# First raw Bass version of the DLRM tower: one-hot and gathered embeddings, per-sample Gram matrices, pair packing and a three-layer MLP

A Trainium2 kernel in raw Bass, reviewed for correctness before it was run.

## The reference

~~~python
import numpy as np
import jax
import jax.numpy as jnp
def _softmax(x, axis=-1):
    return jax.nn.softmax(x, axis=axis)
def _gelu(x):
    return jax.nn.gelu(x, approximate=True)
def _silu(x):
    return jax.nn.silu(x)
def _sigmoid(x):
    return jax.nn.sigmoid(x)
def _layernorm(x, axis=-1, eps=1e-05):
    m = jnp.mean(x, axis=axis, keepdims=True)
    v = jnp.var(x, axis=axis, keepdims=True)
    return (x - m) / jnp.sqrt(v + eps)
def _scatter_add(tgt, idx, src, axis=0):
    return tgt.at[idx].add(src)
def _segment_sum(src, seg, n):
    return jax.ops.segment_sum(src, seg, n)
kernel_name = 'mk_dlrm_tower_d1_rec_r8_b4df61'
def setup_inputs(seed: int=0):
    np.random.seed(seed)
    _w = jnp.asarray
    def _rec_inputs():
        import jax
        import jax.numpy as jnp
        _tk = jax.random.key(seed)
        ids = jnp.stack([jax.random.randint(jax.random.fold_in(_tk, 200 + f), (512,), 0, v, jnp.int32) for f, v in enumerate([1000, 125000, 1250, 1250, 12500, 1250, 12500, 12500, 12500, 1250, 1250, 1250, 1000, 1000, 12500, 1250, 12500, 12500, 1250, 1250, 12500, 1250, 1000, 1250, 1250, 1250])], axis=1)
        tbl_0 = 0.05 * jax.random.normal(jax.random.fold_in(_tk, 500 + 0), (1000, 128), jnp.float32)
        tbl_1 = 0.05 * jax.random.normal(jax.random.fold_in(_tk, 500 + 1), (125000, 128), jnp.float32)
        tbl_2 = 0.05 * jax.random.normal(jax.random.fold_in(_tk, 500 + 2), (1250, 128), jnp.float32)
        tbl_3 = 0.05 * jax.random.normal(jax.random.fold_in(_tk, 500 + 3), (1250, 128), jnp.float32)
        tbl_4 = 0.05 * jax.random.normal(jax.random.fold_in(_tk, 500 + 4), (12500, 128), jnp.float32)
        tbl_5 = 0.05 * jax.random.normal(jax.random.fold_in(_tk, 500 + 5), (1250, 128), jnp.float32)
        tbl_6 = 0.05 * jax.random.normal(jax.random.fold_in(_tk, 500 + 6), (12500, 128), jnp.float32)
        tbl_7 = 0.05 * jax.random.normal(jax.random.fold_in(_tk, 500 + 7), (12500, 128), jnp.float32)
        tbl_8 = 0.05 * jax.random.normal(jax.random.fold_in(_tk, 500 + 8), (12500, 128), jnp.float32)
        tbl_9 = 0.05 * jax.random.normal(jax.random.fold_in(_tk, 500 + 9), (1250, 128), jnp.float32)
        tbl_10 = 0.05 * jax.random.normal(jax.random.fold_in(_tk, 500 + 10), (1250, 128), jnp.float32)
        tbl_11 = 0.05 * jax.random.normal(jax.random.fold_in(_tk, 500 + 11), (1250, 128), jnp.float32)
        tbl_12 = 0.05 * jax.random.normal(jax.random.fold_in(_tk, 500 + 12), (1000, 128), jnp.float32)
        tbl_13 = 0.05 * jax.random.normal(jax.random.fold_in(_tk, 500 + 13), (1000, 128), jnp.float32)
        tbl_14 = 0.05 * jax.random.normal(jax.random.fold_in(_tk, 500 + 14), (12500, 128), jnp.float32)
        tbl_15 = 0.05 * jax.random.normal(jax.random.fold_in(_tk, 500 + 15), (1250, 128), jnp.float32)
        tbl_16 = 0.05 * jax.random.normal(jax.random.fold_in(_tk, 500 + 16), (12500, 128), jnp.float32)
        tbl_17 = 0.05 * jax.random.normal(jax.random.fold_in(_tk, 500 + 17), (12500, 128), jnp.float32)
        tbl_18 = 0.05 * jax.random.normal(jax.random.fold_in(_tk, 500 + 18), (1250, 128), jnp.float32)
        tbl_19 = 0.05 * jax.random.normal(jax.random.fold_in(_tk, 500 + 19), (1250, 128), jnp.float32)
        tbl_20 = 0.05 * jax.random.normal(jax.random.fold_in(_tk, 500 + 20), (12500, 128), jnp.float32)
        tbl_21 = 0.05 * jax.random.normal(jax.random.fold_in(_tk, 500 + 21), (1250, 128), jnp.float32)
        tbl_22 = 0.05 * jax.random.normal(jax.random.fold_in(_tk, 500 + 22), (1000, 128), jnp.float32)
        tbl_23 = 0.05 * jax.random.normal(jax.random.fold_in(_tk, 500 + 23), (1250, 128), jnp.float32)
        tbl_24 = 0.05 * jax.random.normal(jax.random.fold_in(_tk, 500 + 24), (1250, 128), jnp.float32)
        tbl_25 = 0.05 * jax.random.normal(jax.random.fold_in(_tk, 500 + 25), (1250, 128), jnp.float32)
        _rk = jax.random.fold_in(_tk, 7)
        r_dense_features = -0.000520686 + 1.00062 * jax.random.normal(jax.random.fold_in(_rk, 101), (512, 128), jnp.float32)
        W_top1 = 0.0405887 * jax.random.normal(jax.random.fold_in(_tk, 801), (607, 512), jnp.float32)
        W_top2 = 0.0441942 * jax.random.normal(jax.random.fold_in(_tk, 802), (512, 256), jnp.float32)
        W_top3 = 0.0625 * jax.random.normal(jax.random.fold_in(_tk, 803), (256, 1), jnp.float32)
        b_top1 = jnp.zeros((512,), jnp.float32)
        b_top2 = jnp.zeros((256,), jnp.float32)
        return (r_dense_features, ids, tbl_0, tbl_1, tbl_2, tbl_3, tbl_4, tbl_5, tbl_6, tbl_7, tbl_8, tbl_9, tbl_10, tbl_11, tbl_12, tbl_13, tbl_14, tbl_15, tbl_16, tbl_17, tbl_18, tbl_19, tbl_20, tbl_21, tbl_22, tbl_23, tbl_24, tbl_25, W_top1, b_top1, W_top2, b_top2, W_top3)
    r_dense_features, ids, tbl_0, tbl_1, tbl_2, tbl_3, tbl_4, tbl_5, tbl_6, tbl_7, tbl_8, tbl_9, tbl_10, tbl_11, tbl_12, tbl_13, tbl_14, tbl_15, tbl_16, tbl_17, tbl_18, tbl_19, tbl_20, tbl_21, tbl_22, tbl_23, tbl_24, tbl_25, W_top1, b_top1, W_top2, b_top2, W_top3 = _rec_inputs()
    def _L0_rec_setup():
        import jax, jax.numpy as jnp
        import numpy as np
        B, F, D = (2048, 26, 128)
        key = jax.random.key(seed)
        k1, k2 = jax.random.split(key)
        dense_features = jax.random.normal(k1, (B, D), dtype=jnp.float32)
        sparse_values = jax.random.normal(k2, (B, F, D), dtype=jnp.float32)
        return {'dense_features': dense_features, 'sparse_values': sparse_values}
    _L0_rec_all = _L0_rec_setup()
    _L0_rec_in = {k: v for k, v in _L0_rec_all.items() if k in ()}
    del _L0_rec_all
    return {'r_dense_features': r_dense_features, 'ids': ids, 'tbl_0': tbl_0, 'tbl_1': tbl_1, 'tbl_2': tbl_2, 'tbl_3': tbl_3, 'tbl_4': tbl_4, 'tbl_5': tbl_5, 'tbl_6': tbl_6, 'tbl_7': tbl_7, 'tbl_8': tbl_8, 'tbl_9': tbl_9, 'tbl_10': tbl_10, 'tbl_11': tbl_11, 'tbl_12': tbl_12, 'tbl_13': tbl_13, 'tbl_14': tbl_14, 'tbl_15': tbl_15, 'tbl_16': tbl_16, 'tbl_17': tbl_17, 'tbl_18': tbl_18, 'tbl_19': tbl_19, 'tbl_20': tbl_20, 'tbl_21': tbl_21, 'tbl_22': tbl_22, 'tbl_23': tbl_23, 'tbl_24': tbl_24, 'tbl_25': tbl_25, 'W_top1': W_top1, 'b_top1': b_top1, 'W_top2': W_top2, 'b_top2': b_top2, 'W_top3': W_top3}
def reference(r_dense_features, ids, tbl_0, tbl_1, tbl_2, tbl_3, tbl_4, tbl_5, tbl_6, tbl_7, tbl_8, tbl_9, tbl_10, tbl_11, tbl_12, tbl_13, tbl_14, tbl_15, tbl_16, tbl_17, tbl_18, tbl_19, tbl_20, tbl_21, tbl_22, tbl_23, tbl_24, tbl_25, W_top1, b_top1, W_top2, b_top2, W_top3):
    import jax
    import jax.numpy as jnp
    def _L0_rec_ref(dense_features, sparse_values):
        import jax, jax.numpy as jnp
        import numpy as np
        B, F, D = (2048, 26, 128)
        sd = jnp.einsum('bfd,bd->bf', sparse_values, dense_features)
        ss = jnp.einsum('bfd,bgd->bfg', sparse_values, sparse_values)
        iu, ju = jnp.triu_indices(F, k=1)
        pairs = ss[:, iu, ju]
        return jnp.concatenate([dense_features, sd, pairs], axis=1)
    e = jnp.stack([tbl_0[ids[:, 0]], tbl_1[ids[:, 1]], tbl_2[ids[:, 2]], tbl_3[ids[:, 3]], tbl_4[ids[:, 4]], tbl_5[ids[:, 5]], tbl_6[ids[:, 6]], tbl_7[ids[:, 7]], tbl_8[ids[:, 8]], tbl_9[ids[:, 9]], tbl_10[ids[:, 10]], tbl_11[ids[:, 11]], tbl_12[ids[:, 12]], tbl_13[ids[:, 13]], tbl_14[ids[:, 14]], tbl_15[ids[:, 15]], tbl_16[ids[:, 16]], tbl_17[ids[:, 17]], tbl_18[ids[:, 18]], tbl_19[ids[:, 19]], tbl_20[ids[:, 20]], tbl_21[ids[:, 21]], tbl_22[ids[:, 22]], tbl_23[ids[:, 23]], tbl_24[ids[:, 24]], tbl_25[ids[:, 25]]], axis=1)
    z = _L0_rec_ref(r_dense_features, e)
    z = z.reshape(z.shape[0], -1)
    h = jnp.concatenate([z, r_dense_features], axis=1)
    h = jnp.maximum(h @ W_top1 + b_top1, 0.0)
    h = jnp.maximum(h @ W_top2 + b_top2, 0.0)
    y = h @ W_top3
    return y
_drawn_inputs = setup_inputs
def setup_inputs(seed=0):
    import zlib
    import numpy as np
    out = dict(_drawn_inputs(seed))
    spreads = {'b_top1': (0.0, 0.1), 'b_top2': (0.0, 0.1)}
    factors = {}
    for name, (base, spread) in spreads.items():
        noise = np.random.default_rng([zlib.crc32(name.encode()), seed]).standard_normal(out[name].shape)
        drawn = base * np.exp(spread * noise) if base else spread * noise
        out[name] = jnp.asarray(drawn.astype(out[name].dtype))
    for name, factor in factors.items():
        out[name] = (out[name] * factor).astype(out[name].dtype)
    return out
~~~

## The kernel

A first version; none has passed the check yet.

The kernel builds a feature-by-sample tensor `et`. Six small tables come from one-hot matmuls, and twenty features come from indirect gathers followed by TensorE transposes. For each 128-sample tile it forms one 27-column Gram matrix per sample in 32-partition slots, turns them with a VectorE 32x32 block transpose and packs the 351 upper-triangle pairs. The MLP then runs with features on partitions, and the two dense blocks of `W_top1` are summed once into `w1s`. All ordering is by hand-written semaphores over a shared `JOBS` list.

~~~python
import concourse.bass as bass
from concourse import mybir
from contextlib import ExitStack
def dlrm_tower(nc, dense_t, ids, ids_t, tables, w1, b1_t, w2, b2_t, w3_t, out):
    fp32 = mybir.dt.float32
    i32 = mybir.dt.int32
    ALU = mybir.AluOpType
    ACT = mybir.ActivationFunctionType
    P = 128
    D, B = dense_t.shape
    F = len(tables)
    N = F + 1
    SLOT = 32
    TILES = B // P
    H1, H2 = w2.shape
    H1B, H2B = H1 // P, H2 // P
    PAIRS = N * (N - 1) // 2
    KC = 3
    KP = PAIRS // KC
    PAIR0 = [g * (N - 1) - g * (g - 1) // 2 for g in range(N)]
    HALF = SLOT // 2
    BY_PRODUCT = [f for f in (0, 12, 13, 22, 23, 24) if tables[f].shape[0] <= 10 * P]
    GATHERED = [f for f in range(F) if f not in BY_PRODUCT]
    GROUP = 4
    GROUPS = [GATHERED[i:i + GROUP] for i in range(0, len(GATHERED), GROUP)]
    NG = len(GROUPS)
    def full(f):
        return tables[f].shape[0] // P
    def chunks(f):
        rows = tables[f].shape[0]
        return [P] * full(f) + ([rows % P] if rows % P else [])
    MAXC = max(len(chunks(f)) for f in BY_PRODUCT)
    SIZES = sorted({tables[f].shape[0] for f in BY_PRODUCT})
    TBUF = 3
    OBUF = 8
    JBUF = 3
    JOBS = []
    flips = [(t, g) for t in range(TILES) for g in range(NG)]
    for n in range(len(BY_PRODUCT)):
        JOBS.append(("product", n, None))
        for _ in range(2):
            JOBS.append(("flip", *flips.pop(0)))
    for t in range(TILES):
        while flips and flips[0][0] <= t:
            JOBS.append(("flip", *flips.pop(0)))
        for stage in ("gram", "turn", "layer1", "layer2", "layer3"):
            JOBS.append((stage, t, None))
    COLUMN_JOBS = [j for j in JOBS if j[0] in ("product", "flip")]
    def column_jobs_for(t):
        return 1 + max(n for n, j in enumerate(COLUMN_JOBS) if j[0] == "product" or j[1] <= t)
    def runs(group):
        found = []
        for i, f in enumerate(group):
            if found and found[-1][1] + found[-1][2] == f:
                found[-1][2] += 1
            else:
                found.append([i, f, 1])
        return found
    with ExitStack() as ctx:
        def sb(name, shape, dt=fp32):
            return ctx.enter_context(nc.sbuf_tensor(name, shape, dt))
        def ps(name, shape):
            return ctx.enter_context(nc.psum_tensor(name, shape, fp32))
        def sem(name):
            return ctx.enter_context(nc.semaphore(name))
        index = sb("index", [P, TILES, F], i32)
        id_row = sb("id_row", [P, len(BY_PRODUCT), B], i32)
        row_of = {s: sb(f"row_of_{s}", [P, MAXC]) for s in SIZES}
        table = sb("table", [P, TBUF, MAXC, D])
        onehot = sb("onehot", [P, OBUF, B])
        rows = sb("rows", [P, TILES, len(GATHERED), D])
        et = sb("et", [P, B, SLOT])
        dense = sb("dense", [P, B])
        ident = sb("ident", [P, P])
        w1d = sb("w1d", [P, 2, H1])
        w1s = sb("w1s", [P, H1])
        w1p = sb("w1p", [KP, KC, H1])
        w2s = sb("w2s", [P, H1B, H2])
        w3s = sb("w3s", [P, H2B])
        b1s = sb("b1s", [P, H1B])
        b2s = sb("b2s", [P, H2B])
        gram_t = sb("gram_t", [P, F, SLOT])
        pairs = sb("pairs", [P, PAIRS])
        pairs_t = sb("pairs_t", [KP, KC, P])
        h1 = sb("h1", [P, H1B, P])
        h2 = sb("h2", [P, H2B, P])
        y = sb("y", [1, B])
        job_ps = ps("job_ps", [P, JBUF, 512])
        gram_ps = ps("gram_ps", [P, 2, 512])
        z_ps = ps("z_ps", [P, 512])
        h1_ps = ps("h1_ps", [P, 2, 512])
        index_loaded = sem("index_loaded")
        id_row_loaded = [sem(f"id_row_loaded_{n}") for n in range(len(BY_PRODUCT))]
        table_loaded = [sem(f"table_loaded_{n}") for n in range(len(BY_PRODUCT))]
        dense_loaded = sem("dense_loaded")
        w1d_loaded = sem("w1d_loaded")
        w1p_loaded = sem("w1p_loaded")
        w2_loaded = sem("w2_loaded")
        small_loaded = sem("small_loaded")
        gathered = [[sem(f"gathered_{t}_{g}") for g in range(NG)] for t in range(TILES)]
        ident_zeroed = sem("ident_zeroed")
        ident_ready = sem("ident_ready")
        row_of_ready = sem("row_of_ready")
        pad_zeroed = sem("pad_zeroed")
        dense_placed = sem("dense_placed")
        w1_summed = sem("w1_summed")
        onehot_ready = sem("onehot_ready")
        onehot_used = sem("onehot_used")
        flip_done = sem("flip_done")
        job_drained = sem("job_drained")
        gram_done = sem("gram_done")
        gram_turned = sem("gram_turned")
        pairs_packed = sem("pairs_packed")
        pairs_turned = sem("pairs_turned")
        pairs_t_ready = sem("pairs_t_ready")
        h1_done = sem("h1_done")
        h1_ready = sem("h1_ready")
        h2_done = sem("h2_done")
        h2_ready = sem("h2_ready")
        y_done = sem("y_done")
        y_ready = sem("y_ready")
        stored = sem("stored")
        def chunks_before(n):
            return sum(len(chunks(f)) for f in BY_PRODUCT[:n])
        block = ctx.enter_context(nc.Block())
        @block.sync
        def _(sp):
            sp.dma_start(index[:], ids.rearrange("(t p) f -> p t f", p=P)).then_inc(index_loaded, 16)
            for n, f in enumerate(BY_PRODUCT):
                sp.dma_start(id_row[:, n, :], ids_t[f:f + 1, :].to_broadcast([P, B])).then_inc(id_row_loaded[n], 16)
                if n >= TBUF:
                    sp.wait_ge(onehot_used, chunks_before(n - TBUF + 1))
                c, rest = full(f), tables[f].shape[0] % P
                sp.dma_start(table[:, n % TBUF, 0:c, :],
                             tables[f][0:c * P, :].rearrange("(p c) d -> p c d", c=c)).then_inc(table_loaded[n], 16)
                if rest:
                    sp.dma_start(table[0:rest, n % TBUF, c, :], tables[f][c * P:c * P + rest, :])\
                      .then_inc(table_loaded[n], 16)
            sp.wait_ge(y_ready, TILES)
            sp.dma_start(out.rearrange("b a -> a b"), y[:]).then_inc(stored, 16)
            sp.wait_ge(stored, 16)
        @block.gpsimd
        def _(pool):
            nc.gpsimd.memset(ident[:], 0.0).then_inc(ident_zeroed, 1)
            for s in SIZES:
                c = s // P
                nc.gpsimd.iota(row_of[s][:, 0:c], [[1, c]], base=0, channel_multiplier=c,
                               allow_small_or_imprecise_dtypes=True).then_inc(row_of_ready, 1)
                nc.gpsimd.iota(row_of[s][:, c:c + 1], [[0, 1]], base=c * P, channel_multiplier=1,
                               allow_small_or_imprecise_dtypes=True).then_inc(row_of_ready, 1)
            pool.wait_ge(ident_zeroed, 1)
            nc.gpsimd.affine_select(out=ident[:], in_=ident[:], compare_op=ALU.not_equal, fill=1.0, base=0,
                                    pattern=[[-1, P]], channel_multiplier=1).then_inc(ident_ready, 1)
            pool.wait_ge(index_loaded, 16)
            for t in range(TILES):
                for g, group in enumerate(GROUPS):
                    for i, f in enumerate(group):
                        nc.gpsimd.indirect_dma_start(
                            rows[:, t, g * GROUP + i, :], None, tables[f],
                            bass.IndirectOffsetOnAxis(index[:, t, f:f + 1], 0)).then_inc(gathered[t][g], 16)
        @block.vector
        def _(dve):
            nc.vector.memset(et[:, :, N:SLOT], 0.0).then_inc(pad_zeroed, 1)
            dve.wait_ge(row_of_ready, 2 * len(SIZES))
            done = [0]
            def make_onehots(n, f):
                dve.wait_ge(id_row_loaded[n], 16)
                for c, k in enumerate(chunks(f)):
                    if done[0] >= OBUF:
                        dve.wait_ge(onehot_used, done[0] - OBUF + 1)
                    nc.vector.tensor_scalar(onehot[0:k, done[0] % OBUF, :], id_row[0:k, n, :],
                                            row_of[tables[f].shape[0]][0:k, c:c + 1], None,
                                            ALU.is_equal).then_inc(onehot_ready, 1)
                    done[0] += 1
            def pack_pairs(t):
                dve.wait_ge(gram_done, t + 1)
                if t:
                    dve.wait_ge(pairs_packed, F * t)
                nc.vector.transpose(
                    gram_t[:].rearrange("p g (k i) -> p g k i", k=2),
                    gram_ps[:, :, 0:HALF * N].rearrange("p k (i g) -> p g k i", g=N)[:, 0:F])\
                    .then_inc(gram_turned, 1)
                dve.wait_ge(gram_turned, t + 1)
                if t:
                    dve.wait_ge(pairs_turned, t)
                for g in range(F):
                    nc.vector.tensor_copy(pairs[:, PAIR0[g]:PAIR0[g] + F - g],
                                          gram_t[:, g, g + 1:N]).then_inc(pairs_packed, 1)
            for kind, a, b in JOBS:
                if kind == "product":
                    make_onehots(a, BY_PRODUCT[a])
                    if a == 0:
                        dve.wait_ge(w1d_loaded, 32)
                        nc.vector.tensor_tensor(w1s[:], w1d[:, 0, :], w1d[:, 1, :], ALU.add).then_inc(w1_summed, 1)
                elif kind == "gram":
                    pack_pairs(a)
        @block.scalar
        def _(act):
            act.dma_start(dense[:], dense_t).then_inc(dense_loaded, 16)
            act.dma_start(w1d[:, 0, :], w1[0:P, :]).then_inc(w1d_loaded, 16)
            act.dma_start(w1d[:, 1, :], w1[P + PAIRS:, :]).then_inc(w1d_loaded, 16)
            act.dma_start(w1p[:], w1[P:P + PAIRS, :].rearrange("(c p) n -> p c n", p=KP)).then_inc(w1p_loaded, 16)
            act.dma_start(w2s[:], w2.rearrange("(c p) n -> p c n", p=P)).then_inc(w2_loaded, 16)
            act.dma_start(b1s[:], b1_t).then_inc(small_loaded, 16)
            act.dma_start(b2s[:], b2_t).then_inc(small_loaded, 16)
            act.dma_start(w3s[:], w3_t).then_inc(small_loaded, 16)
            act.wait_ge(dense_loaded, 16)
            nc.scalar.activation(et[:, :, 0], dense[:], ACT.Copy).then_inc(dense_placed, 1)
            drained = 0
            for kind, a, b in JOBS:
                if kind == "product":
                    act.wait_ge(onehot_used, chunks_before(a + 1))
                    nc.scalar.activation(et[:, :, BY_PRODUCT[a] + 1], job_ps[:, drained % JBUF, :],
                                         ACT.Copy).then_inc(job_drained, 1)
                    drained += 1
                elif kind == "flip":
                    act.wait_ge(flip_done, NG * a + b + 1)
                    found = runs(GROUPS[b])
                    for i, f, k in found:
                        copy = nc.scalar.activation(
                            et[:, a * P:(a + 1) * P, f + 1:f + 1 + k].rearrange("p b f -> p f b"),
                            job_ps[:, drained % JBUF, i * P:(i + k) * P].rearrange("p (f b) -> p f b", b=P),
                            ACT.Copy)
                    copy.then_inc(job_drained, 1)
                    drained += 1
                elif kind == "turn":
                    act.wait_ge(pairs_turned, a + 1)
                    if a:
                        act.wait_ge(h1_done, 2 * a)
                    nc.scalar.activation(pairs_t[:].rearrange("p c b -> p (c b)"), z_ps[0:KP, 0:KC * P],
                                         ACT.Copy).then_inc(pairs_t_ready, 1)
                elif kind == "layer1":
                    if a == 0:
                        act.wait_ge(small_loaded, 48)
                    else:
                        act.wait_ge(h2_done, a)
                    for m in range(H1B):
                        act.wait_ge(h1_done, 2 * a + m // 2 + 1)
                        nc.scalar.activation(h1[:, m, :], h1_ps[:, m // 2, (m % 2) * P:(m % 2 + 1) * P],
                                             ACT.Relu, bias=b1s[:, m:m + 1]).then_inc(h1_ready, 1)
                elif kind == "layer2":
                    act.wait_ge(h2_done, a + 1)
                    if a:
                        act.wait_ge(y_done, a)
                    for m in range(H2B):
                        nc.scalar.activation(h2[:, m, :], z_ps[:, m * P:(m + 1) * P], ACT.Relu,
                                             bias=b2s[:, m:m + 1]).then_inc(h2_ready, 1)
                elif kind == "layer3":
                    act.wait_ge(y_done, a + 1)
                    nc.scalar.activation(y[:, a * P:(a + 1) * P], h1_ps[0:1, 0, 0:P], ACT.Copy)\
                      .then_inc(y_ready, 1)
        @block.tensor
        def _(pe):
            pe.wait_ge(ident_ready, 1)
            jobs = 0
            for kind, a, b in JOBS:
                if kind in ("product", "flip"):
                    bank = jobs % JBUF
                    if jobs >= JBUF:
                        pe.wait_ge(job_drained, jobs - JBUF + 1)
                    jobs += 1
                if kind == "product":
                    rest = tables[BY_PRODUCT[a]].shape[0] % P
                    pe.wait_ge(table_loaded[a], 32 if rest else 16)
                    sizes = chunks(BY_PRODUCT[a])
                    for c, k in enumerate(sizes):
                        used = chunks_before(a) + c
                        pe.wait_ge(onehot_ready, used + 1)
                        nc.tensor.matmul(job_ps[:, bank, :], table[0:k, a % TBUF, c, :],
                                         onehot[0:k, used % OBUF, :], start=c == 0,
                                         stop=c == len(sizes) - 1).then_inc(onehot_used, 1)
                elif kind == "flip":
                    pe.wait_ge(gathered[a][b], 16 * len(GROUPS[b]))
                    for i in range(len(GROUPS[b])):
                        flip = nc.tensor.transpose(job_ps[:, bank, i * P:(i + 1) * P],
                                                   rows[:, a, b * GROUP + i, :], ident[:])
                    flip.then_inc(flip_done, 1)
                elif kind == "gram":
                    pe.wait_ge(job_drained, column_jobs_for(a))
                    if a == 0:
                        pe.wait_ge(dense_placed, 1)
                        pe.wait_ge(pad_zeroed, 1)
                    else:
                        pe.wait_ge(gram_turned, a)
                    for q in range(P // SLOT):
                        for i in range(SLOT):
                            e = et[:, a * P + q * SLOT + i, :]
                            o = (i % HALF) * N
                            gram = nc.tensor.matmul(gram_ps[q * SLOT:(q + 1) * SLOT, i // HALF, o:o + N],
                                                    e, e[:, 0:N], start=True, stop=True)
                    gram.then_inc(gram_done, 1)
                elif kind == "turn":
                    if a:
                        pe.wait_ge(h2_ready, H2B * a)
                    for c in range(KC):
                        pe.wait_ge(pairs_packed, F * a + sum(PAIR0[g] < (c + 1) * KP for g in range(F)))
                        turn = nc.tensor.transpose(z_ps[0:KP, c * P:(c + 1) * P],
                                                   pairs[:, c * KP:(c + 1) * KP], ident[:])
                    turn.then_inc(pairs_turned, 1)
                elif kind == "layer1":
                    if a == 0:
                        pe.wait_ge(w1_summed, 1)
                        pe.wait_ge(dense_loaded, 16)
                        pe.wait_ge(w1p_loaded, 16)
                    else:
                        pe.wait_ge(y_ready, a)
                    for m in range(H1B):
                        o = h1_ps[:, m // 2, (m % 2) * P:(m % 2 + 1) * P]
                        nc.tensor.matmul(o, w1s[:, m * P:(m + 1) * P], dense[:, a * P:(a + 1) * P],
                                         start=True, stop=False)
                        if m == 0:
                            pe.wait_ge(pairs_t_ready, a + 1)
                        for c in range(KC):
                            layer = nc.tensor.matmul(o, w1p[:, c, m * P:(m + 1) * P], pairs_t[:, c, :],
                                                     start=False, stop=c == KC - 1)
                        if m % 2:
                            layer.then_inc(h1_done, 1)
                elif kind == "layer2":
                    if a == 0:
                        pe.wait_ge(w2_loaded, 16)
                    for m in range(H2B):
                        for c in range(H1B):
                            if m == 0:
                                pe.wait_ge(h1_ready, H1B * a + c + 1)
                            layer = nc.tensor.matmul(z_ps[:, m * P:(m + 1) * P], w2s[:, c, m * P:(m + 1) * P],
                                                     h1[:, c, :], start=c == 0, stop=c == H1B - 1)
                    layer.then_inc(h2_done, 1)
                else:
                    pe.wait_ge(h2_ready, H2B * (a + 1))
                    if a == 0:
                        pe.wait_ge(small_loaded, 48)
                    for c in range(H2B):
                        layer = nc.tensor.matmul(h1_ps[0:1, 0, 0:P], w3s[:, c:c + 1], h2[:, c, :],
                                                 start=c == 0, stop=c == H2B - 1)
                    layer.then_inc(y_done, 1)
def kernel(**inputs):
    import numpy as np
    import concourse.bacc as bacc
    from concourse.bass_utils import run_bass_kernel_spmd
    def columns(v):
        return v.reshape(-1, 128).T
    given = {
        "dense_t": np.asarray(inputs["r_dense_features"]).T,
        "ids": np.asarray(inputs["ids"]),
        "ids_t": np.asarray(inputs["ids"]).T,
        **{f"tbl_{f}": np.asarray(inputs[f"tbl_{f}"]) for f in range(26)},
        "w1": np.asarray(inputs["W_top1"]),
        "b1_t": columns(np.asarray(inputs["b_top1"])),
        "w2": np.asarray(inputs["W_top2"]),
        "b2_t": columns(np.asarray(inputs["b_top2"])),
        "w3_t": columns(np.asarray(inputs["W_top3"])),
    }
    nc = bacc.Bacc("TRN2", target_bir_lowering=False, num_devices=1)
    arrays, aps = {}, {}
    for name, array in given.items():
        arrays[name] = np.ascontiguousarray(array)
        aps[name] = nc.dram_tensor(name, arrays[name].shape, mybir.dt.from_np(arrays[name].dtype),
                                   kind="ExternalInput").ap()
    out = nc.dram_tensor("out", (512, 1), mybir.dt.float32, kind="ExternalOutput").ap()
    dlrm_tower(nc, aps["dense_t"], aps["ids"], aps["ids_t"], [aps[f"tbl_{f}"] for f in range(26)],
               aps["w1"], aps["b1_t"], aps["w2"], aps["b2_t"], aps["w3_t"], out)
    return run_bass_kernel_spmd(nc, [arrays], core_ids=[0]).results[0]["out"]
~~~

## The check

The check is the build for the chip, then a run in the instruction-level simulator with its race detector on. The run must end, and the outputs must be finite and agree with the reference within bounds. The ways it can end:

A. it passes
B. a data race: two accesses to the same memory (SBUF, PSUM or DRAM) that nothing orders, a PSUM bank conflict among them
C. a semaphore race: a wait that different increments can meet, or an increment or clear that is not ordered with a wait and can change what the wait sees
D. deadlock or hang: instructions wait on each other for ever, whether the build finds the cycle, the simulator stops, or the run times out
E. NaN or inf turns up in an output or on the way
F. wrong values: finite, but they differ from the reference by more than the check allows
G. a read of memory that was never written or still holds another tile's data, or an access out of bounds
H. the build refuses the kernel: no space, an operand or instruction that the hardware rules do not allow, or a check of the builder such as low-precision accumulation
I. the chip stops the program with an error

## The review, before the run

**Space.** SBUF adds up to about 181,400 bytes per partition, the largest being `et` at 65,536 and `rows` at 40,960. That is below the roughly 208 KiB usable. PSUM takes 3+2+1+2 = 8 banks exactly. About 60 semaphores are used.

**Job banks.** Job j waits `job_drained >= j-2`, so job j-3, the last user of bank j%3, has been read. ScalarE adds one per job. For a flip with two runs ([9,10,11,14] and [19,20,21,25]) only the last copy increments, which relies on ScalarE's in-order queue. `flip_done` reaches `NG*a+b+1` in JOBS order. Every flip group has four members, so all 512 columns are written.

**One-hots and tables.** Chunk counts are 8,8,8,8,10,10. `onehot_used` rises once per matmul. Slot reuse waits `done-7`, and table reuse waits `chunks_before(n-2)`: 8, 16, 24. Both are exact. `row_of` holds p*c+j, matching the `"(p c) d -> p c d"` load, and the remainder column holds c*128+p over 104 or 98 partitions. The two DMAs on `table_loaded` are awaited as a total of 32. IDs below 1250 compare exactly in fp32.

**et.** `column_jobs_for` gives 16, 16, 21, 26, so all six products and the tile's flips are drained before its Gram. Later flips write other sample ranges. The pad memset and slot 0 are disjoint columns, and both are awaited before the first Gram.

**Gram.** Sample q*32+i goes to quadrant q, bank i//16, columns (i%16)*27. The largest end is 432. `start=True` clears bits, not data, over its bank and quadrant, and nothing accumulates there. The next Gram waits `gram_turned >= a`.

**VectorE turn.** The input streams as (g,k,i), 32 values per g, so a block transpose puts sample k*16+i on the partition and slot m on the free axis. Then `gram_t[b,g,m]` is the wanted product, and all source words are written because the slot pads are zero. The read after write waits on `gram_turned`. Overwriting `gram_t` waits `pairs_packed >= 26t`, and overwriting `pairs` waits `pairs_turned >= t`.

**Pairs.** `PAIR0` runs 0, 26, 51, ..., 350. g=0 gives the dense products and the rest follow triu order. Transpose chunk 0 waits for g=0..4, which cover columns 0..119, while the next copy begins at 120. The later chunks follow the same count.

**z_ps and h1_ps.** `turn` waits `h2_ready >= 2a`. Layer 2 follows `pairs_t_ready`. Layer 1 for a>0 waits `y_ready >= a`, and layer 3 follows all four `h1_ready` increments. `h1_done` rises once per finished bank, so ScalarE reads bank 0 while TensorE writes bank 1. Accumulation groups sharing a bank run one after another. `pairs_t`, `h1` and `h2` are rewritten only after `h1_done >= 2a`, `h2_done >= a` and `y_done >= a`.

**Progress.** SP, Pool, VectorE, ScalarE and TensorE all follow the JOBS order. No wait depends on an instruction behind it in its own queue, directly or through another engine. `y_ready` reaches 4 before the store.

**Layout and numerics.** `W_top1` splits as 128+351+128 = 607, and `w1p` rows are c*117+p. The bias columns match the output blocks. All matmuls are fp32.

**Least trust.** The `nc.vector.transpose` call has three free dimensions (26,2,16), an element step of 27 and a source across two banks. The arithmetic is right if blocks are cut from the element stream. A builder that wants 32 in the last dimension would refuse it, and a different blocking would give wrong values. The second doubt is Gram outputs starting at partition 96 with no tile position passed. The Trainium skill's "TensorE: Matmul & The Clock Gate" lists 96 as a legal start and takes the column tile from the output's start partition, so this should build.

Chances: A 0.64, B 0.06, C 0.02, D 0.03, E 0.02, F 0.06, G 0.02, H 0.14, I 0.01.

Forecast: A

## The result

The version passed the check.

## Why

The version passed the build, the simulator run and the race detector. No earlier try and no run with a part left out is shown, so each broken variant below is reasoned from the code and marked not run.

**Columns of `et` before the first Gram.** ScalarE fills `et` by jobs, and TensorE waits `pe.wait_ge(job_drained, column_jobs_for(a))`. The first 18 column jobs are six products at positions 0, 3, 6, 9, 12 and 15, each followed by two flips. Tile 0's flips sit at 1, 2, 4, 5 and 7. Because `column_jobs_for` also counts every product, the first wait is 16. Counting tile 0's flips alone would give 8, and the product at 15 (table 24) would not be ordered before the Gram (not run). The products at 9 and 12 would still be ordered, because TensorE's bank wait for column job 17 already needs `job_drained` at 15.

**Remainder chunks.** Tables of 1000 and 1250 rows leave 104 and 98 rows. The load writes only `table[0:rest, n % TBUF, c, :]`, and both matmul operands stop there, as `table[0:k, a % TBUF, c, :]` and `onehot[0:k, used % OBUF, :]`. Taking all 128 rows would bring in table rows that the remainder load never wrote (not run).

**Gram placement.** `o = (i % HALF) * N` with bank `i // HALF` ends at column 432. Thirty-two samples side by side need 864 columns, and sample 18 would run past 512, so one bank would not do (not run). The next tile's Gram waits `pe.wait_ge(gram_turned, a)`, so VectorE has finished with both banks first.

**The VectorE turn.** The source view is (g, k, i), with 32 samples for each g. The pass shows that the builder accepts this strided view over two banks. The values agree with the reference, so in the simulator the blocks are cut from the element stream. The copies that follow wait `dve.wait_ge(gram_turned, t + 1)` although the same engine wrote `gram_t`. The Trainium skill's "VectorE: DVE Perf Modes" says that engine's drain alone does not make such a read safe.

**Packed pairs.** Chunk 0 of the turn reads columns 0 to 116. `PAIR0` starts 0, 26, 51, 75, 98, 120, so `sum(PAIR0[g] < (c + 1) * KP for g in range(F))` gives 5, and those five copies cover columns 0 to 119. A count of 4 would leave columns 98 to 116 unordered against TensorE's read (not run). VectorE repacks `pairs` only after `dve.wait_ge(pairs_turned, t)`.

**Shared PSUM banks.** `z_ps` holds the turned pairs and then layer 2. TensorE waits `pairs_t_ready` within layer 1 before layer 2 writes, and `h2_ready` at `H2B * a` before the next turn. `h1_ps` holds layer 1 and then layer 3. Layer 2 waits for all four `h1_ready` increments, and the next layer 1 waits `pe.wait_ge(y_ready, a)`. `h1_done` rises only at odd m, when a whole bank is finished, so ScalarE does not read a bank that TensorE is still writing.

**DMA counts.** Where several DMAs share a semaphore, the wait is for the full sum: 32 on `w1d_loaded`, 48 on `small_loaded`, `16 * len(GROUPS[b])` on `gathered`. No partial count is trusted.

**Not settled.** One pass does not show which waits are needed and which only repeat an order that already holds. It gives no error margin and no timing.

## On a chip

No run on a chip is shown. The Trainium skill's "PSUM — Partial Sum Buffer" says that two engines in one bank and quadrant at once raise an error and can return wrong data; the code's semaphores keep the engines apart, but only the simulator has confirmed it. The strided VectorE transpose across two banks is likewise confirmed only there.

## The review in hindsight

The forecast was right. The step that decided it was counting waits with real numbers: `column_jobs_for` as 16, 16, 21, 26, table reuse at 8, 16, 24, and pair chunk 0 against columns 0 to 119. Those counts hold when redone from the code.

The review put its largest doubt on `nc.vector.transpose` and said that "A builder that wants 32 in the last dimension would refuse it, and a different blocking would give wrong values." That was a fair place to leave open, since the code alone does not show how the builder cuts blocks. The pass closed both halves for the build and the simulator.

One thin spot is real. The review gave the remainder sizes only for `row_of` and did not say that the `0:k` slices keep both matmul operands inside written rows. It also passed over `pool.wait_ge(ident_zeroed, 1)`, which orders the memset of `ident` before `affine_select`. Both hold in the code, but they were not written down as closed.

## What to carry to other kernels

When several producers fill one buffer out of tile order, work out the consumer's wait as a position in the shared job list, and check that it covers producers that serve every tile. When a consumer starts on part of a buffer, compare the last column it reads with the last column written at that count. Where a chunk is partly filled, check that every operand stops at the same row. Where several DMAs in flight share a semaphore, wait for the full sum of all of them, since intermediate values do not tell which bytes have landed.
